# A change to a kernel

A Trainium2 kernel in Tile for eight cores. Each change is traced through the code before it is run; then its result is given, and at the end why.

## The inputs

From the reference program:

~~~python
kernel_name = 'mk_seq_preln_d1_jaxref_r8_4159b4'
~~~

The reference program's inputs, by name, type and shape, before any split over the cores:

~~~text
L0_attn_x: bfloat16 [8, 256, 256]
L0_attn_log_decay: bfloat16 [16]
L0_attn_Wq: bfloat16 [256, 256]
L0_attn_Wk: bfloat16 [256, 256]
L0_attn_Wv: bfloat16 [256, 256]
L0_attn_Wo: bfloat16 [256, 256]
L0_attn_Wg1: bfloat16 [256, 16]
L0_attn_Wg2: bfloat16 [16, 256]
L0_attn_norm_w: bfloat16 [256]
L0_ffn_router_w: bfloat16 [256, 8]
L0_ffn_gate_w: bfloat16 [8, 256, 512]
L0_ffn_up_w: bfloat16 [8, 256, 512]
L0_ffn_down_w: bfloat16 [8, 512, 256]
~~~

## The kernel

This version passes the check below.

~~~python
import concourse.bass as bass
from concourse import mybir
BF = mybir.dt.bfloat16
F32 = mybir.dt.float32
F16 = mybir.dt.float16
I32 = mybir.dt.int32
AF = mybir.ActivationFunctionType
ALU = mybir.AluOpType
AX = mybir.AxisListType
EPS = 1e-5
BIG = 16384.0
GROUP = [list(range(8))]
def input_shard_spec():
    return {"L0_attn_x": (("core_a", "core_b", "hbm"), None, None)}
def kernel(tc, ins, outs):
    nc = tc.nc
    V, S, G, T = nc.vector, nc.scalar, nc.gpsimd, nc.tensor
    out = outs[0]
    i = {k[3:]: v for k, v in ins.items()}
    with tc.sbuf_pool(name="sb", bufs=1) as sb, tc.psum_pool(name="ps", bufs=8) as pp, tc.manual_schedule():
        def st(shape, dt, name):
            return sb.tile(shape, dt, name=name)
        def pt(dt=F32):
            return pp.tile([128, 512 if dt == F32 else 1024], dt, name="ps", tag="ps")
        x = st([128, 2, 256], BF, "x")
        nc.sync.dma_start(out=x[:], in_=i["attn_x"][0].rearrange("(a p) d -> p a d", p=128))
        ldb = st([128, 16], BF, "ldb")
        nc.scalar.dma_start(out=ldb[:], in_=i["attn_log_decay"][:][None, :].broadcast_to([128, 16]))
        def wload(eng, name, cols):
            t = st([128, 2, cols], BF, "w_" + name)
            eng.dma_start(out=t[:], in_=i[name].rearrange("(k p) e -> p k e", p=128))
            return t
        wq = wload(nc.sync, "attn_Wq", 256)
        wk = wload(nc.sync, "attn_Wk", 256)
        wv = st([128, 2, 272], BF, "wv")
        nc.sync.dma_start(out=wv[:, :, 0:256], in_=i["attn_Wv"].rearrange("(k p) e -> p k e", p=128))
        nc.sync.dma_start(out=wv[:, :, 256:272], in_=i["attn_Wg1"].rearrange("(k p) e -> p k e", p=128))
        wg2 = st([16, 256], BF, "wg2")
        nc.sync.dma_start(out=wg2[:], in_=i["attn_Wg2"][:, :])
        wo = wload(nc.sync, "attn_Wo", 256)
        rw = wload(nc.sync, "ffn_router_w", 8)
        nw16 = st([128, 2], BF, "nw16")
        nc.sync.dma_start(out=nw16[:], in_=i["attn_norm_w"].rearrange("(a p) -> p a", a=2))
        gw = st([128, 8, 2, 512], BF, "gw")
        uw = st([128, 8, 2, 512], BF, "uw")
        dw = st([128, 8, 4, 256], BF, "dw")
        for e in range(8):
            nc.sync.dma_start(out=gw[:, e], in_=i["ffn_gate_w"][e].rearrange("(k p) f -> p k f", p=128))
            nc.sync.dma_start(out=uw[:, e], in_=i["ffn_up_w"][e].rearrange("(k p) f -> p k f", p=128))
            nc.sync.dma_start(out=dw[:, e], in_=i["ffn_down_w"][e].rearrange("(k p) f -> p k f", p=128))
        small = dict(allow_small_or_imprecise_dtypes=True)
        onesb = st([128, 512], BF, "onesb")
        V.memset(onesb[:], 1.0)
        scr = st([128, 2], F32, "scr")
        V.memset(scr[:], 0.0)
        def table(func):
            S.activation(scr[:, 1:2], scr[:, 0:1], func)
        def warm(n, cols=512):
            p = pt()
            for _ in range(n):
                T.matmul(p[:, 0:cols], lhsT=onesb[:, 0:128], rhs=onesb[:, 0:cols], start=True, stop=True)
        table(AF.Exp)
        warm(3)
        onesf = st([128, 128], F32, "onesf")
        V.memset(onesf[:], 1.0)
        meanw = st([128, 128], BF, "meanw")
        V.memset(meanw[:], 1.0 / 256.0)
        blk = st([128, 8, 16], F32, "blk")
        V.memset(blk[:], 1.0)
        mhalf = st([128, 2], F32, "mhalf")
        V.memset(mhalf[:], -0.5)
        epst = st([128, 2], F32, "epst")
        V.memset(epst[:, 0:1], EPS)
        V.memset(epst[:, 1:2], EPS * 306.25)
        idb = st([128, 128], BF, "idb")
        G.affine_select(out=idb[:], in_=onesb[:, 0:128], pattern=[[-1, 128]], compare_op=ALU.is_equal, fill=0.0, base=0, channel_multiplier=1)
        dif = st([128, 32], F32, "dif")
        G.iota(dif[:], pattern=[[4, 32]], base=0, channel_multiplier=-1, **small)
        V.tensor_scalar(dif[:], dif[:], -3.0, None, ALU.max)
        c03 = st([128, 4], F32, "c03")
        G.iota(c03[:], pattern=[[1, 4]], base=0, channel_multiplier=0, **small)
        c41 = st([128, 32], F32, "c41")
        G.iota(c41[:], pattern=[[4, 32]], base=1, channel_multiplier=0, **small)
        for c, b in ((1, 0), (-1, 15)):
            G.affine_select(out=blk[:], in_=blk[:], pattern=[[-16 * c, 8], [0, 16]], compare_op=ALU.is_ge, fill=0.0, base=b, channel_multiplier=c)
        idf = st([128, 128], F32, "idf")
        G.affine_select(out=idf[:], in_=onesf[:], pattern=[[-1, 128]], compare_op=ALU.is_equal, fill=0.0, base=0, channel_multiplier=1)
        vz = st([128, 2, 2, 8, 32], F32, "vz")
        V.memset(vz[:].rearrange("p a b c d -> p (a b c d)"), 0.0)
        xt = st([128, 2, 256], BF, "xt")
        pxt = pt(BF)
        for k in range(2):
            for t in range(2):
                T.transpose(pxt[:, 256 * k + 128 * t : 256 * k + 128 * t + 128], x[:, t, 128 * k : 128 * k + 128], idb[:])
        S.copy(xt[:].rearrange("p a b -> p (a b)"), pxt[:, 0:512])
        def ln_var(srcs, nm):
            mv = st([128, 2, 2], F32, "mv" + nm)
            bs = [st([128, 6], F32, f"bs{nm}{t}") for t in range(2)]
            for t in range(2):
                V.bn_stats(bs[t][:], srcs[t])
            for t in range(2):
                V.bn_aggr(mv[:, t], bs[t][:])
            return mv
        mv1 = ln_var([x[:, 0], x[:, 1]], "1")
        rstd = st([128, 2], F32, "rstd")
        V.tensor_scalar(rstd[:], mv1[:, :, 1], EPS, None, ALU.add)
        ee = st([128, 648], F32, "ee")
        dpa = ee[:, 0:512].rearrange("p (a b) -> p a b", a=16)
        dqa = ee[:, 512:576].rearrange("p (a b) -> p a b", a=16)
        qa = ee[:, 576:640].rearrange("p (a b) -> p a b", a=2)
        qb = ee[:, 640:648].rearrange("p (a b) -> p a b", a=2)
        def outer(eng, dst, l, r):
            n, m = dst.shape[1], dst.shape[2]
            eng.tensor_tensor(dst, l.unsqueeze(2).broadcast_to([128, n, m]), r.unsqueeze(1).broadcast_to([128, n, m]), ALU.mult)
        ldm = st([128, 2, 8], F32, "ldm")
        ldc = st([128, 2], F32, "ldc")
        outer(G, dpa[:, 0:8], ldb[:, 0:8], dif[:])
        G.tensor_tensor(ldm[:], ldb[:].rearrange("p (a b) -> p a b", a=2), blk[:, :, 0].unsqueeze(1).broadcast_to([128, 2, 8]), ALU.mult)
        outer(G, dqa, ldb[:], c03[:])
        G.tensor_tensor(rstd[:], rstd[:], mhalf[:], ALU.pow)
        S.activation(ee[:, 0:256], ee[:, 0:256], AF.Exp)
        outer(V, dpa[:, 8:16], ldb[:, 8:16], dif[:])
        V.tensor_reduce(ldc[:], ldm[:], AX.X, ALU.add)
        outer(V, qa, ldc[:], c41[:])
        outer(V, qb, ldc[:], c03[:])
        S.activation(ee[:, 256:648], ee[:, 256:648], AF.Exp)
        warm(1)
        pmean = pt()
        for k in range(2):
            T.matmul(pmean[:, 0:256], lhsT=meanw[:], rhs=xt[:, k, :], start=(k == 0), stop=(k == 1))
        xc = st([128, 2, 256], F32, "xc")
        xhi = st([128, 2, 256], BF, "xhi")
        xlo = st([128, 2, 256], BF, "xlo")
        for k in range(2):
            V.tensor_tensor(xc[:, k], xt[:, k], pmean[:, 0:256], ALU.subtract)
            S.copy(xhi[:, k], xc[:, k])
        for k in range(2):
            V.tensor_tensor(xlo[:, k], xc[:, k], xhi[:, k], ALU.subtract)
        table(AF.Silu)
        warm(2)
        pR = pt()
        rb = st([128, 256], F32, "rb")
        for t in range(2):
            T.matmul(pR[:, 128 * t : 128 * t + 128], lhsT=rstd[:, t : t + 1].broadcast_to([128, 128]), rhs=idf[:], start=True, stop=True)
        V.tensor_copy(rb[:], pR[:, 0:256])
        par = st([128, 2], F32, "par")
        V.tensor_reduce(par[:, 0:1], blk[:, 0::2, 0:1].rearrange("p a b -> p (a b)"), AX.X, ALU.add)
        V.tensor_reduce(par[:, 1:2], blk[:, 1::2, 0:1].rearrange("p a b -> p (a b)"), AX.X, ALU.add)
        pq = [pt(), pt()]
        pk = [pt(), pt()]
        def proj_qk(h):
            n = 0
            for k in range(2):
                for xx in (xhi, xlo):
                    for dst, w in ((pq[h], wq), (pk[h], wk)):
                        T.matmul(dst[:, 0:256], lhsT=w[:, k, 128 * h : 128 * h + 128], rhs=xx[:, k, :], start=(n == 0), stop=(n == 3))
                    n += 1
        def proj_tok(dst, w, t):
            n = 0
            for k in range(2):
                for xx in (xhi, xlo):
                    T.matmul(dst, lhsT=xx[:, k, 128 * t : 128 * t + 128], rhs=w[:, k, :], start=(n == 0), stop=(n == 3))
                    n += 1
        proj_qk(0)
        proj_qk(1)
        qT = st([128, 2, 256], F32, "qT")
        ks = st([128, 2, 256], F32, "ks")
        kTm = [st([128, 2, 256], F32, f"kT{j}") for j in range(2)]
        def scale_qk(h):
            V.tensor_tensor(qT[:, h], pq[h][:, 0:256], rb[:], ALU.mult)
            V.tensor_tensor(ks[:, h], pk[h][:, 0:256], rb[:], ALU.mult)
        def silu_qk(h):
            S.activation(qT[:, h], qT[:, h], AF.Silu)
            for j in range(2):
                S.activation(kTm[j][:, h], ks[:, h], AF.Silu, scale=par[:, j : j + 1])
        dm = st([128, 16, 128], F32, "dm")
        def dm_mul(eng, g):
            eng.tensor_tensor(
                dm[:, 2 * g : 2 * g + 2].rearrange("p h (a b) -> p h a b", b=4),
                dpa[:, 2 * g : 2 * g + 2].unsqueeze(3).broadcast_to([128, 2, 32, 4]),
                dqa[:, 2 * g : 2 * g + 2].unsqueeze(2).broadcast_to([128, 2, 32, 4]),
                ALU.mult,
            )
        def dm_sel(g):
            G.affine_select(out=dm[:, 2 * g : 2 * g + 2], in_=dm[:, 2 * g : 2 * g + 2], pattern=[[0, 2], [1, 128]], compare_op=ALU.is_ge, fill=0.0, base=0, channel_multiplier=-1)
        for g in range(4):
            dm_mul(G, g)
            dm_sel(g)
        scale_qk(0)
        silu_qk(0)
        scale_qk(1)
        silu_qk(1)
        for g in range(4, 8):
            dm_mul(V, g)
            dm_sel(g)
        pv = [pt(), pt()]
        proj_tok(pv[0][:, 0:272], wv, 0)
        scd = st([128, 16, 2, 128], F32, "scd")
        sc = {}
        def scores(h):
            sc[h] = [pt() for _ in range(4)]
            for j in range(2):
                for t in range(2):
                    for g in range(4):
                        T.matmul(
                            sc[h][g][:, 256 * j + 128 * t : 256 * j + 128 * t + 128],
                            lhsT=kTm[j][32 * g : 32 * g + 32, h, 128 * t : 128 * t + 128],
                            rhs=qT[32 * g : 32 * g + 32, h, 128 * t : 128 * t + 128],
                            start=True, stop=True, tile_position=(32 * g, 0),
                        )
        def decay(h, g, how):
            hd = 8 * h + 2 * g
            dmb = dm[:, hd : hd + 2].unsqueeze(2).broadcast_to([128, 2, 2, 128])
            s4 = sc[h][g][:].rearrange("p (j a b) -> p j a b", j=2, a=2)
            if how == "copy":
                S.copy(scd[:, hd : hd + 2], s4)
            elif how == "pool":
                G.tensor_tensor(scd[:, hd : hd + 2], scd[:, hd : hd + 2], dmb, ALU.mult)
            else:
                V.tensor_tensor(scd[:, hd : hd + 2], s4, dmb, ALU.mult)
        scores(0)
        decay(0, 3, "copy")
        decay(0, 3, "pool")
        proj_tok(pv[1][:, 0:272], wv, 1)
        pkt = pt()
        proj_tok(pkt[:, 0:256], wk, 0)
        decay(0, 0, "dve")
        g1 = st([128, 2, 16], F32, "g1")
        ktok = st([128, 16, 16], F32, "ktok")
        ktz = st([128, 2, 8, 32], F32, "ktz")
        G.memset(ktz[:].rearrange("p a b c -> p (a b c)"), 0.0)
        for t in range(2):
            vv = pv[t][:, 0:256].rearrange("p (a j c) -> p j a c", a=8, j=2)
            for j in range(2):
                S.activation(vz[:, t, j, :, 16 * j : 16 * j + 16], vv[:, j], AF.Silu, scale=rstd[:, t : t + 1])
            S.activation(g1[:, t], pv[t][:, 256:272], AF.Copy, scale=rstd[:, t : t + 1])
            if t == 0:
                S.activation(ktok[:], pkt[:, 0:256].rearrange("p (a b) -> p a b", a=16), AF.Silu, scale=rstd[:, 0:1])
        decay(0, 1, "dve")
        decay(0, 2, "dve")
        scores(1)
        for j in range(2):
            G.tensor_tensor(ktz[:, j, :, 16 * j : 16 * j + 16], ktok[:, j::2, :], dm[:, j::2, 127:128].broadcast_to([128, 8, 16]), ALU.mult)
        decay(1, 0, "dve")
        decay(1, 1, "dve")
        qd = st([128, 2, 128], F32, "qd")
        V.tensor_tensor(
            qd[:].rearrange("p h (a b) -> p h a b", b=4), qa.unsqueeze(3).broadcast_to([128, 2, 32, 4]), qb.unsqueeze(2).broadcast_to([128, 2, 32, 4]), ALU.mult
        )
        qdT = st([128, 2, 128], F32, "qdT")
        V.tensor_tensor(qdT[:], qT[:, :, 128:256], qd[:], ALU.mult)
        decay(1, 3, "copy")
        decay(1, 3, "pool")
        decay(1, 2, "dve")
        smk = st([128, 2, 128], F32, "smk")
        wg2f = st([16, 256], F32, "wg2f")
        og = st([128, 2, 256], F32, "og")
        sq = st([128, 2, 256], F32, "sq")
        on = st([128, 2, 256], F32, "on")
        rr = st([128, 2, 16], F32, "rr")
        rre = st([128, 2, 16, 16], F32, "rre")
        po = {}
        def o_T(h, *tt):
            if 0 in tt:
                po[h] = pt()
            for t in tt:
                if t == 1:
                    for g in range(4):
                        gs = slice(32 * g, 32 * g + 32)
                        T.matmul(po[h][gs, 128:256], lhsT=smk[gs, h, gs], rhs=qdT[gs, h], start=True, stop=False, tile_position=(32 * g, 32 * g), skip_group_check=True)
                for j in range(2):
                    for g in range(4):
                        T.matmul(
                            po[h][32 * g : 32 * g + 32, 128 * t : 128 * t + 128],
                            lhsT=vz[:, t, j, 4 * h + g, :],
                            rhs=scd[:, 8 * h + 2 * g + j, t],
                            start=(t == 0 and j == 0), stop=(j == 1), tile_position=(0, 32 * g), skip_group_check=True,
                        )
        def gate_o(h):
            V.scalar_tensor_tensor(og[:, h], th[:, h], 1.0, po[h][:, 0:256], ALU.add, ALU.mult)
            S.activation(sq[:, h], og[:, h], AF.Square)
        def rms(h):
            pms = pt()
            for t in range(2):
                T.matmul(pms[:, 8 * t : 8 * t + 8], lhsT=sq[:, h, 128 * t : 128 * t + 128], rhs=blks[:], start=True, stop=True)
            V.tensor_scalar(rr[:, h], pms[:, 0:16], EPS, None, ALU.add)
            V.reciprocal(rr[:, h], rr[:, h])
            S.activation(rre[:, h], rr[:, h].unsqueeze(2).broadcast_to([128, 16, 16]), AF.Sqrt)
        def norm_o(h):
            prb = pt()
            for t in range(2):
                T.transpose(prb[:, 128 * t : 128 * t + 128], rre[:, h, 8 * t : 8 * t + 8].rearrange("p a b -> p (a b)"), idf[:])
            V.scalar_tensor_tensor(on[:, h], og[:, h], nwh[:, h : h + 1], prb[:, 0:256], ALU.mult, ALU.mult)
        def project(t, h):
            ts = slice(128 * t, 128 * t + 128)
            T.matmul(px[t][:, 0:264], lhsT=on[:, h, ts], rhs=ro[:, h, :], start=False, stop=(h == 1))
        rx = st([128, 2, 272], BF, "rx")
        G.memset(rx[:, 0, 128:256], 0.0)
        G.memset(rx[:, 1, 0:128], 0.0)
        G.tensor_copy(rx[:, 0, 0:128], idb[:])
        G.tensor_copy(rx[:, 1, 128:256], idb[:])
        ro = st([128, 2, 264], F32, "ro")
        G.tensor_copy(ro[:, :, 0:256], wo[:])
        pr = pt()
        for k in range(2):
            T.matmul(pr[:, 0:8], lhsT=onesb[:, 0:128], rhs=rw[:, k, :], start=(k == 0), stop=(k == 1))
        pw = pt(BF)
        woT = st([128, 2, 256], BF, "woT")
        for e in range(2):
            for d in range(2):
                T.transpose(pw[:, 256 * e + 128 * d : 256 * e + 128 * d + 128], wo[:, d, 128 * e : 128 * e + 128], idb[:])
        S.copy(woT[:].rearrange("p a b -> p (a b)"), pw[:, 0:512])
        rcf = st([128, 2, 8], F32, "rcf")
        rm = st([128, 8], F32, "rm")
        V.tensor_scalar(rm[:], pr[:, 0:8], 1.0 / 256.0, None, ALU.mult)
        V.tensor_tensor(rcf[:], rw[:], rm[:].unsqueeze(1).broadcast_to([128, 2, 8]), ALU.subtract)
        V.tensor_copy(rx[:, :, 256:264], rcf[:])
        V.tensor_tensor(rx[:, :, 264:272], rcf[:], rx[:, :, 256:264], ALU.subtract)
        blks = st([128, 8], F32, "blks")
        V.tensor_scalar(blks[:], blk[:, :, 0], 1.0 / 64.0, None, ALU.mult)
        nwh = st([128, 2], F32, "nwh")
        V.tensor_scalar(nwh[:], nw16[:], 0.5, None, ALU.mult)
        S.copy(wg2f[:], wg2[:])
        pg1 = pt()
        g1T = st([16, 256], F32, "g1T")
        for t in range(2):
            T.transpose(pg1[0:16, 128 * t : 128 * t + 128], g1[:, t], idf[:])
        S.copy(g1T[:], pg1[0:16, 0:256])
        o_T(0, 0)
        pkv = pt()
        for h in range(2):
            for j in range(2):
                T.matmul(pkv[:, 128 * h : 128 * h + 128], lhsT=ktz[:, j, 4 * h : 4 * h + 4, :].rearrange("p a b -> p (a b)"), rhs=vz[:, 0, j, 4 * h : 4 * h + 4, :].rearrange("p a b -> p (a b)"), start=(j == 0), stop=(j == 1))
        S.copy(smk[:].rearrange("p a b -> p (a b)"), pkv[:, 0:256])
        pg = pt()
        th = st([128, 2, 256], F32, "th")
        for h in range(2):
            T.matmul(pg[:, 256 * h : 256 * h + 256], lhsT=wg2f[:, 128 * h : 128 * h + 128], rhs=g1T[:], start=True, stop=True)
            S.activation(th[:, h], pg[:, 256 * h : 256 * h + 256], AF.Tanh, scale=0.5)
        table(AF.Sqrt)
        o_T(0, 1)
        gate_o(0)
        w8 = st([128, 8], F32, "w8")
        G.iota(w8[:], pattern=[[-1, 8]], base=8, channel_multiplier=0, **small)
        ut = st([128, 128], BF, "ut")
        G.affine_select(out=ut[:], in_=onesb[:, 0:128], pattern=[[1, 128]], compare_op=ALU.is_gt, fill=0.0, base=0, channel_multiplier=-1)
        eb = st([128, 8], BF, "eb")
        G.iota(eb[:], pattern=[[256, 8]], base=0, channel_multiplier=0, **small)
        G.affine_select(out=eb[:], in_=eb[:], pattern=[[0, 8]], compare_op=ALU.is_equal, fill=0.0, base=0, channel_multiplier=1)
        iov = st([128, 8, 64], F16, "iov")
        G.iota(iov[:], pattern=[[256, 8], [1, 64]], base=0, channel_multiplier=0, **small)
        thr = st([128, 8, 3], F32, "thr")
        G.iota(thr[:], pattern=[[0, 8], [64, 3]], base=64, channel_multiplier=0, **small)
        ovv = st([128, 8, 3], F32, "ovv")
        G.iota(ovv[:], pattern=[[256, 8], [64, 3]], base=64 - int(BIG), channel_multiplier=0, **small)
        ove = st([128, 8, 3], F32, "ove")
        G.iota(ove[:], pattern=[[1, 8], [0, 3]], base=0, channel_multiplier=0, **small)
        one24 = st([128, 24], F32, "one24")
        G.memset(one24[:], 1.0)
        rms(0)
        pwr = pt()
        for d in range(2):
            n = 0
            for e in range(2):
                for j in range(2):
                    T.matmul(pwr[:, 8 * d : 8 * d + 8], lhsT=woT[:, e, 128 * d : 128 * d + 128], rhs=rx[:, e, 256 + 8 * j : 264 + 8 * j], start=(n == 0), stop=(n == 3))
                    n += 1
        V.tensor_copy(ro[:, :, 256:264], pwr[:, 0:16].rearrange("p (d e) -> p d e", d=2))
        o_T(1, 0, 1)
        gate_o(1)
        norm_o(0)
        px = [pt(), pt()]
        for t in range(2):
            ts = slice(128 * t, 128 * t + 128)
            for k in range(2):
                T.matmul(px[t][:, 0:264], lhsT=xt[:, k, ts], rhs=rx[:, k, 0:264], start=(k == 0), stop=False)
                T.matmul(px[t][:, 256:264], lhsT=xt[:, k, ts], rhs=rx[:, k, 264:272], start=False, stop=(k == 1), skip_group_check=True)
        rms(1)
        for t in range(2):
            project(t, 0)
        warm(3, 256)
        norm_o(1)
        warm(3, 256)
        for t in range(2):
            project(t, 1)
        mxz = st([128, 2], F32, "mxz")
        for t in range(2):
            V.tensor_reduce(mxz[:, t : t + 1], px[t][:, 256:264], AX.X, ALU.max)
        mv2 = ln_var([px[0][:, 0:256], px[1][:, 0:256]], "2")
        sd = st([128, 2], F32, "sd")
        sd17 = st([128, 2], F32, "sd17")
        S.activation(sd17[:], mv2[:, :, 1], AF.Sqrt, scale=306.25, bias=epst[:, 1:2])
        S.activation(sd[:], mv2[:, :, 1], AF.Sqrt, bias=epst[:, 0:1])
        warm(7, 256)
        mc = st([128, 2], F32, "mc")
        V.tensor_tensor(mc[:], mxz[:], sd17[:], ALU.min)
        t8 = st([128, 2, 8], F32, "t8")
        wm = st([128, 2], F32, "wm")
        oh = st([128, 2, 8], BF, "oh")
        for t in range(2):
            V.scalar_tensor_tensor(t8[:, t], px[t][:, 256:264], mc[:, t : t + 1], w8[:], ALU.is_ge, ALU.mult)
        rstd2 = st([128, 2], F32, "rstd2")
        V.reciprocal(rstd2[:], sd[:])
        V.tensor_reduce(wm[:], t8[:], AX.X, ALU.max)
        nb2 = st([128, 2], F32, "nb2")
        V.scalar_tensor_tensor(nb2[:], mv2[:, :, 0], -1.0, rstd2[:], ALU.mult, ALU.mult)
        for t in range(2):
            V.tensor_scalar(oh[:, t], w8[:], wm[:, t : t + 1], None, ALU.is_equal)
        hb = st([128, 2, 256], BF, "hb")
        x1 = st([128, 2, 256], F32, "x1")
        for t in range(2):
            S.activation(hb[:, t], px[t][:, 0:256], AF.Identity, scale=rstd2[:, t : t + 1], bias=nb2[:, t : t + 1])
        pc = pt()
        for t in range(2):
            c = pc[:, 8 * t : 8 * t + 8]
            T.matmul(c, lhsT=onesb[:, 0:128], rhs=eb[:], start=True, stop=False)
            if t == 1:
                T.matmul(c, lhsT=onesb[:, 0:128], rhs=oh[:, 0], start=False, stop=False)
            T.matmul(c, lhsT=ut[:], rhs=oh[:, t], start=False, stop=True)
        for t in range(2):
            T.matmul(pc[:, 16:24], lhsT=onesb[:, 0:128], rhs=oh[:, t], start=(t == 0), stop=(t == 1))
        warm(4, 256)
        sl = st([128, 2], F32, "sl")
        tr = st([128, 2, 8], F32, "tr")
        for t in range(2):
            V.scalar_tensor_tensor(tr[:, t], pc[:, 8 * t : 8 * t + 8], 0.0, oh[:, t], ALU.add, ALU.mult, accum_out=sl[:, t : t + 1])
        pm = st([128, 2, 704], BF, "pm")
        for t in range(2):
            V.tensor_scalar(pm[:, t, 0:512], iov[:].rearrange("p a b -> p (a b)"), sl[:, t : t + 1], None, ALU.is_equal)
        xs = st([128, 2, 704], BF, "xs")
        def dispatch(c0, c1):
            w = c1 - c0
            p = pt()
            for d in range(2):
                for t in range(2):
                    T.matmul(p[:, 256 * d : 256 * d + w], lhsT=hb[:, t, 128 * d : 128 * d + 128], rhs=pm[:, t, c0:c1], start=(t == 0), stop=(t == 1))
            S.copy(xs[:, 0, c0:c1], p[:, 0:w])
            V.tensor_copy(xs[:, 1, c0:c1], p[:, 256 : 256 + w])
        dispatch(0, 256)
        dispatch(256, 512)
        def overflow():
            fl = st([128, 24], F32, "fl")
            V.tensor_tensor(fl[:].rearrange("p (e r) -> p e r", r=3), pc[:, 16:24].unsqueeze(2).broadcast_to([128, 8, 3]), thr[:], ALU.is_gt)
            rk = st([128, 24], F32, "rk")
            V.tensor_tensor_scan(rk[:], one24[:], fl[:], 0.0, ALU.mult, ALU.add)
            gk = st([128, 24], F32, "gk")
            V.tensor_tensor(gk[:], rk[:], fl[:], ALU.mult)
            ob = st([128, 3], F32, "ob")
            oe = st([128, 3], F32, "oe")
            t24 = st([128, 6, 24], F32, "t24")
            for c in range(3):
                V.scalar_tensor_tensor(t24[:, c], gk[:], float(c + 1), ovv[:].rearrange("p e r -> p (e r)"), ALU.is_equal, ALU.mult, accum_out=ob[:, c : c + 1])
            for c in range(3):
                V.scalar_tensor_tensor(t24[:, 3 + c], gk[:], float(c + 1), ove[:].rearrange("p e r -> p (e r)"), ALU.is_equal, ALU.mult, accum_out=oe[:, c : c + 1])
            oei = st([128, 3], I32, "oei")
            V.tensor_copy(oei[:], oe[:])
            so = st([128, 2, 3], F32, "so")
            for t in range(2):
                V.tensor_scalar(so[:, t], ob[:], -1.0, sl[:, t : t + 1], ALU.mult, ALU.add)
            V.tensor_scalar(so[:], so[:], -BIG, None, ALU.add)
            for t in range(2):
                for c in range(3):
                    V.tensor_scalar(pm[:, t, 512 + 64 * c : 576 + 64 * c], iov[:, 0, :], so[:, t, c : c + 1], None, ALU.is_equal)
            dispatch(512, 704)
            return oei
        ys = st([128, 7, 256], BF, "ys")
        page = [(128 * k, 128) for k in range(4)] + [(512 + 64 * c, 64) for c in range(3)]
        def gate_up(k, experts):
            pgt = pt()
            pup = pt()
            for dst, w in ((pgt, gw), (pup, uw)):
                for j, e in enumerate(experts):
                    for m in range(4):
                        for kk in range(2):
                            wsel = w[:, e, kk, 128 * m : 128 * m + 128] if isinstance(e, int) else w[:, bass.ds(e, 1), kk, 128 * m : 128 * m + 128]
                            T.matmul(dst[:, 256 * j + 64 * m : 256 * j + 64 * m + 64], lhsT=wsel, rhs=xs[:, kk, page[k][0] + 64 * j : page[k][0] + 64 * j + 64], start=(kk == 0), stop=(kk == 1))
            n = 256 * len(experts)
            sg = sb.tile([128, 512], BF, name="sg", tag="sg", bufs=3)
            hh = sb.tile([128, 512], BF, name="hh", tag="hh", bufs=3)
            S.activation(sg[:, 0:n], pgt[:, 0:n], AF.Silu)
            V.tensor_tensor(hh[:, 0:n], pup[:, 0:n], sg[:, 0:n], ALU.mult)
            return hh
        def down(k, experts, hh):
            py = pt()
            for m in range(4):
                for j, e in enumerate(experts):
                    wsel = dw[:, e, m, :] if isinstance(e, int) else dw[:, bass.ds(e, 1), m, :]
                    T.matmul(py[64 * j : 64 * j + 64, 0:256], lhsT=hh[:, 256 * j + 64 * m : 256 * j + 64 * m + 64], rhs=wsel, start=(m == 0), stop=(m == 3), tile_position=(0, 64 * j), skip_group_check=True)
            w = 64 * len(experts)
            S.copy(ys[0:w, k], py[0:w, 0:256])
        pmT = st([128, 7, 256], BF, "pmT")
        def transposes(ks):
            p = pt(BF)
            for q, k in enumerate(ks):
                s0, w = page[k]
                for t in range(2):
                    T.transpose(p[0:w, 256 * q + 128 * t : 256 * q + 128 * t + 128], pm[:, t, s0 : s0 + w], idb[:])
            w = page[ks[0]][1]
            V.tensor_copy(pmT[0:w, ks[0] : ks[-1] + 1].rearrange("p a b -> p (a b)"), p[0:w, 0 : 256 * len(ks)])
        chunks = [[2 * k, 2 * k + 1] for k in range(4)]
        hh = {0: gate_up(0, chunks[0])}
        hh[1] = gate_up(1, chunks[1])
        oei = overflow()
        down(0, chunks[0], hh[0])
        hh[2] = gate_up(2, chunks[2])
        transposes([0, 1, 2, 3])
        down(1, chunks[1], hh[1])
        hh[3] = gate_up(3, chunks[3])
        for t in range(2):
            S.copy(x1[:, t], px[t][:, 0:256])
        pb = st([128, 2], F32, "pb")
        V.tensor_tensor(pb[:], mc[:], rstd2[:], ALU.mult)
        S.activation(pb[:], pb[:], AF.Tanh, scale=0.5)
        V.tensor_scalar(pb[:], pb[:], 0.5, 0.5, ALU.mult, ALU.add)
        transposes([4, 5, 6])
        down(2, chunks[2], hh[2])
        er = [nc.tensor.value_load(oei[0:1, c : c + 1], min_val=0, max_val=7) for c in range(3)]
        chunks += [[r] for r in er]
        hh[4] = gate_up(4, chunks[4])
        down(3, chunks[3], hh[3])
        hh[5] = gate_up(5, chunks[5])
        down(4, chunks[4], hh[4])
        hh[6] = gate_up(6, chunks[6])
        down(5, chunks[5], hh[5])
        down(6, chunks[6], hh[6])
        ob_t = [st([128, 256], BF, f"ob_t{t}") for t in range(2)]
        every = [st([128, 8, 256], BF, f"every{t}") for t in range(2)]
        pf = [pt(), pt()]
        for k in range(7):
            w = page[k][1]
            for t in range(2):
                T.matmul(pf[t][:, 0:256], lhsT=pmT[0:w, k, 128 * t : 128 * t + 128], rhs=ys[0:w, k], start=(k == 0), stop=(k == 6))
        for t in range(2):
            V.scalar_tensor_tensor(ob_t[t][:], pf[t][:, 0:256], pb[:, t : t + 1], x1[:, t], ALU.mult, ALU.add)
        with tc.collective(replica_groups=GROUP, shared_outs=[every[0][:], every[1][:]], sems=2) as cc:
            recv = cc.sems
            for t in range(2):
                cc.remote_dma_broadcast_einops(every[t][:], ob_t[t][:], remote_sem=recv[t], repeat="R p f -> S p R f")
            for t in range(2):
                cc.wait_inc(recv[t], 16, acquire=[every[t][:]])
                (nc.sync if t == 0 else nc.scalar).dma_start(out=out.rearrange("r (a p) d -> p a r d", p=128)[:, t], in_=every[t][:])
~~~

## The check

Each version is built for the chip and then run in the instruction-level simulator with its race detector on. The run must end, and the outputs must be finite and agree with the reference within bounds. A version can fail by a data race, a semaphore race, a deadlock, NaN or inf, wrong values, a read of memory that it has not written, or a refusal by the build. The simulator fills memory that was never written with NaN and refuses most reads of bytes that still belong to an earlier tile. Tile gives a tile its slot at its first write; tiles of one tag take their slots in the order in which the code first writes them, while other ready work may be reordered; a deadlock over slots is found when the kernel is built.

## Change 1, to the kernel above

~~~diff
--- before.py
+++ after.py
@@ -35,8 +35,11 @@
         wv = st([128, 2, 272], BF, "wv")
         nc.sync.dma_start(out=wv[:, :, 0:256], in_=i["attn_Wv"].rearrange("(k p) e -> p k e", p=128))
         nc.sync.dma_start(out=wv[:, :, 256:272], in_=i["attn_Wg1"].rearrange("(k p) e -> p k e", p=128))
-        wg2 = st([16, 256], BF, "wg2")
-        nc.sync.dma_start(out=wg2[:], in_=i["attn_Wg2"][:, :])
+        wg2 = st([48, 256], BF, "wg2")
+        g1s = st([48, 256], BF, "g1s")
+        V.memset(wg2[:], 0.0)
+        for r in (0, 32):
+            nc.sync.dma_start(out=wg2[r : r + 16, :], in_=i["attn_Wg2"][:, :])
         wo = wload(nc.sync, "attn_Wo", 256)
         rw = wload(nc.sync, "ffn_router_w", 8)
         nw16 = st([128, 2], BF, "nw16")
@@ -84,6 +87,8 @@
         for c, b in ((1, 0), (-1, 15)):
             G.affine_select(out=blk[:], in_=blk[:], pattern=[[-16 * c, 8], [0, 16]], compare_op=ALU.is_ge, fill=0.0, base=b, channel_multiplier=c)
         idf = st([128, 128], F32, "idf")
+        ktz = st([128, 2, 8, 32], F32, "ktz")
+        G.memset(ktz[:].rearrange("p a b c -> p (a b c)"), 0.0)
         G.affine_select(out=idf[:], in_=onesf[:], pattern=[[-1, 128]], compare_op=ALU.is_equal, fill=0.0, base=0, channel_multiplier=1)
         vz = st([128, 2, 2, 8, 32], F32, "vz")
         V.memset(vz[:].rearrange("p a b c d -> p (a b c d)"), 0.0)
@@ -105,8 +110,8 @@
         rstd = st([128, 2], F32, "rstd")
         V.tensor_scalar(rstd[:], mv1[:, :, 1], EPS, None, ALU.add)
         ee = st([128, 648], F32, "ee")
-        dpa = ee[:, 0:512].rearrange("p (a b) -> p a b", a=16)
-        dqa = ee[:, 512:576].rearrange("p (a b) -> p a b", a=16)
+        dpa = [ee[:, 0:256].rearrange("p (a b) -> p a b", a=8), ee[:, 320:576].rearrange("p (a b) -> p a b", a=8)]
+        dqa = ee[:, 256:320].rearrange("p (a b) -> p a b", a=16)
         qa = ee[:, 576:640].rearrange("p (a b) -> p a b", a=2)
         qb = ee[:, 640:648].rearrange("p (a b) -> p a b", a=2)
         def outer(eng, dst, l, r):
@@ -114,16 +119,16 @@
             eng.tensor_tensor(dst, l.unsqueeze(2).broadcast_to([128, n, m]), r.unsqueeze(1).broadcast_to([128, n, m]), ALU.mult)
         ldm = st([128, 2, 8], F32, "ldm")
         ldc = st([128, 2], F32, "ldc")
-        outer(G, dpa[:, 0:8], ldb[:, 0:8], dif[:])
+        outer(G, dpa[0], ldb[:, 0:8], dif[:])
         G.tensor_tensor(ldm[:], ldb[:].rearrange("p (a b) -> p a b", a=2), blk[:, :, 0].unsqueeze(1).broadcast_to([128, 2, 8]), ALU.mult)
         outer(G, dqa, ldb[:], c03[:])
         G.tensor_tensor(rstd[:], rstd[:], mhalf[:], ALU.pow)
-        S.activation(ee[:, 0:256], ee[:, 0:256], AF.Exp)
-        outer(V, dpa[:, 8:16], ldb[:, 8:16], dif[:])
+        S.activation(ee[:, 0:320], ee[:, 0:320], AF.Exp)
+        outer(V, dpa[1], ldb[:, 8:16], dif[:])
         V.tensor_reduce(ldc[:], ldm[:], AX.X, ALU.add)
         outer(V, qa, ldc[:], c41[:])
         outer(V, qb, ldc[:], c03[:])
-        S.activation(ee[:, 256:648], ee[:, 256:648], AF.Exp)
+        S.activation(ee[:, 320:648], ee[:, 320:648], AF.Exp)
         warm(1)
         pmean = pt()
         for k in range(2):
@@ -177,7 +182,7 @@
         def dm_mul(eng, g):
             eng.tensor_tensor(
                 dm[:, 2 * g : 2 * g + 2].rearrange("p h (a b) -> p h a b", b=4),
-                dpa[:, 2 * g : 2 * g + 2].unsqueeze(3).broadcast_to([128, 2, 32, 4]),
+                dpa[g // 4][:, 2 * (g % 4) : 2 * (g % 4) + 2].unsqueeze(3).broadcast_to([128, 2, 32, 4]),
                 dqa[:, 2 * g : 2 * g + 2].unsqueeze(2).broadcast_to([128, 2, 32, 4]),
                 ALU.mult,
             )
@@ -218,42 +223,13 @@
                 G.tensor_tensor(scd[:, hd : hd + 2], scd[:, hd : hd + 2], dmb, ALU.mult)
             else:
                 V.tensor_tensor(scd[:, hd : hd + 2], s4, dmb, ALU.mult)
-        scores(0)
-        decay(0, 3, "copy")
-        decay(0, 3, "pool")
-        proj_tok(pv[1][:, 0:272], wv, 1)
-        pkt = pt()
-        proj_tok(pkt[:, 0:256], wk, 0)
-        decay(0, 0, "dve")
-        g1 = st([128, 2, 16], F32, "g1")
-        ktok = st([128, 16, 16], F32, "ktok")
-        ktz = st([128, 2, 8, 32], F32, "ktz")
-        G.memset(ktz[:].rearrange("p a b c -> p (a b c)"), 0.0)
-        for t in range(2):
-            vv = pv[t][:, 0:256].rearrange("p (a j c) -> p j a c", a=8, j=2)
-            for j in range(2):
-                S.activation(vz[:, t, j, :, 16 * j : 16 * j + 16], vv[:, j], AF.Silu, scale=rstd[:, t : t + 1])
-            S.activation(g1[:, t], pv[t][:, 256:272], AF.Copy, scale=rstd[:, t : t + 1])
-            if t == 0:
-                S.activation(ktok[:], pkt[:, 0:256].rearrange("p (a b) -> p a b", a=16), AF.Silu, scale=rstd[:, 0:1])
-        decay(0, 1, "dve")
-        decay(0, 2, "dve")
-        scores(1)
-        for j in range(2):
-            G.tensor_tensor(ktz[:, j, :, 16 * j : 16 * j + 16], ktok[:, j::2, :], dm[:, j::2, 127:128].broadcast_to([128, 8, 16]), ALU.mult)
-        decay(1, 0, "dve")
-        decay(1, 1, "dve")
-        qd = st([128, 2, 128], F32, "qd")
-        V.tensor_tensor(
-            qd[:].rearrange("p h (a b) -> p h a b", b=4), qa.unsqueeze(3).broadcast_to([128, 2, 32, 4]), qb.unsqueeze(2).broadcast_to([128, 2, 32, 4]), ALU.mult
-        )
-        qdT = st([128, 2, 128], F32, "qdT")
-        V.tensor_tensor(qdT[:], qT[:, :, 128:256], qd[:], ALU.mult)
-        decay(1, 3, "copy")
-        decay(1, 3, "pool")
-        decay(1, 2, "dve")
-        smk = st([128, 2, 128], F32, "smk")
-        wg2f = st([16, 256], F32, "wg2f")
+        rx = st([128, 2, 272], BF, "rx")
+        ro = st([128, 2, 264], F32, "ro")
+        woT = st([128, 2, 256], BF, "woT")
+        rcf = st([128, 2, 8], F32, "rcf")
+        rm = st([128, 8], F32, "rm")
+        blks = st([128, 8], F32, "blks")
+        nwh = st([128, 2], F32, "nwh")
         og = st([128, 2, 256], F32, "og")
         sq = st([128, 2, 256], F32, "sq")
         on = st([128, 2, 256], F32, "on")
@@ -267,7 +243,7 @@
                 if t == 1:
                     for g in range(4):
                         gs = slice(32 * g, 32 * g + 32)
-                        T.matmul(po[h][gs, 128:256], lhsT=smk[gs, h, gs], rhs=qdT[gs, h], start=True, stop=False, tile_position=(32 * g, 32 * g), skip_group_check=True)
+                        T.matmul(po[h][gs, 128:256], lhsT=smk[gs, 32 * h : 32 * h + 32], rhs=qdT[gs, h], start=True, stop=False, tile_position=(32 * g, 32 * g), skip_group_check=True)
                 for j in range(2):
                     for g in range(4):
                         T.matmul(
@@ -277,7 +253,7 @@
                             start=(t == 0 and j == 0), stop=(j == 1), tile_position=(0, 32 * g), skip_group_check=True,
                         )
         def gate_o(h):
-            V.scalar_tensor_tensor(og[:, h], th[:, h], 1.0, po[h][:, 0:256], ALU.add, ALU.mult)
+            V.scalar_tensor_tensor(og[:, h], th[:, 256 * h : 256 * h + 256], 1.0, po[h][:, 0:256], ALU.add, ALU.mult)
             S.activation(sq[:, h], og[:, h], AF.Square)
         def rms(h):
             pms = pt()
@@ -294,52 +270,84 @@
         def project(t, h):
             ts = slice(128 * t, 128 * t + 128)
             T.matmul(px[t][:, 0:264], lhsT=on[:, h, ts], rhs=ro[:, h, :], start=False, stop=(h == 1))
-        rx = st([128, 2, 272], BF, "rx")
+        scores(0)
+        decay(0, 3, "copy")
+        proj_tok(pv[1][:, 0:272], wv, 1)
+        pkt = pt()
+        proj_tok(pkt[:, 0:256], wk, 0)
+        pr = pt()
+        for k in range(2):
+            T.matmul(pr[:, 0:8], lhsT=onesb[:, 0:128], rhs=rw[:, k, :], start=(k == 0), stop=(k == 1))
+        decay(0, 0, "dve")
+        g1 = st([128, 2, 16], F32, "g1")
+        ktok = st([128, 16, 16], F32, "ktok")
+        def silu_v(t):
+            vv = pv[t][:, 0:256].rearrange("p (a j c) -> p j a c", a=8, j=2)
+            for j in range(2):
+                S.activation(vz[:, t, j, :, 16 * j : 16 * j + 16], vv[:, j], AF.Silu, scale=rstd[:, t : t + 1])
+            S.activation(g1[:, t], pv[t][:, 256:272], AF.Copy, scale=rstd[:, t : t + 1])
+        silu_v(0)
+        S.activation(ktok[:], pkt[:, 0:256].rearrange("p (a b) -> p a b", a=16), AF.Silu, scale=rstd[:, 0:1])
+        S.activation(rm[:], pr[:, 0:8], AF.Copy, scale=1.0 / 256.0)
+        silu_v(1)
+        decay(0, 1, "dve")
+        decay(0, 2, "dve")
+        decay(0, 3, "pool")
+        scores(1)
+        for j in range(2):
+            V.tensor_tensor(ktz[:, j, :, 16 * j : 16 * j + 16], ktok[:, j::2, :], dm[:, j::2, 127:128].broadcast_to([128, 8, 16]), ALU.mult)
+        qd = st([128, 2, 128], F32, "qd")
+        G.tensor_tensor(
+            qd[:].rearrange("p h (a b) -> p h a b", b=4), qa.unsqueeze(3).broadcast_to([128, 2, 32, 4]), qb.unsqueeze(2).broadcast_to([128, 2, 32, 4]), ALU.mult
+        )
+        pg1 = pt()
+        for t in range(2):
+            T.transpose(pg1[0:16, 128 * t : 128 * t + 128], g1[:, t], idf[:])
+        S.copy(g1s[0:16], pg1[0:16, 0:256])
+        decay(1, 3, "copy")
+        decay(1, 0, "dve")
+        V.tensor_tensor(g1s[32:48], pg1[0:16, 0:256], g1s[0:16], ALU.subtract)
+        pkv = pt()
+        for h in range(2):
+            for g in range(4):
+                for j in range(2):
+                    T.matmul(
+                        pkv[32 * g : 32 * g + 32, 32 * h : 32 * h + 32], lhsT=ktz[:, j, 4 * h + g, :], rhs=vz[:, 0, j, 4 * h + g, :],
+                        start=(j == 0), stop=(j == 1), tile_position=(0, 32 * g), skip_group_check=True,
+                    )
+        smk = st([128, 64], F32, "smk")
+        S.copy(smk[:], pkv[:, 0:64])
+        o_T(0, 0)
+        pg = pt()
+        th = st([128, 512], F32, "th")
+        for h in range(2):
+            T.matmul(pg[:, 256 * h : 256 * h + 256], lhsT=wg2[:, 128 * h : 128 * h + 128], rhs=g1s[:], start=True, stop=True)
+        S.activation(th[:], pg[:], AF.Tanh, scale=0.5)
+        table(AF.Sqrt)
+        qdT = st([128, 2, 128], F32, "qdT")
+        V.tensor_tensor(qdT[:], qT[:, :, 128:256], qd[:], ALU.mult)
+        decay(1, 3, "pool")
+        decay(1, 1, "dve")
+        decay(1, 2, "dve")
         G.memset(rx[:, 0, 128:256], 0.0)
         G.memset(rx[:, 1, 0:128], 0.0)
         G.tensor_copy(rx[:, 0, 0:128], idb[:])
         G.tensor_copy(rx[:, 1, 128:256], idb[:])
-        ro = st([128, 2, 264], F32, "ro")
+        G.tensor_tensor(rcf[:], rw[:], rm[:].unsqueeze(1).broadcast_to([128, 2, 8]), ALU.subtract)
+        G.tensor_copy(rx[:, :, 256:264], rcf[:])
+        G.tensor_tensor(rx[:, :, 264:272], rcf[:], rx[:, :, 256:264], ALU.subtract)
         G.tensor_copy(ro[:, :, 0:256], wo[:])
-        pr = pt()
-        for k in range(2):
-            T.matmul(pr[:, 0:8], lhsT=onesb[:, 0:128], rhs=rw[:, k, :], start=(k == 0), stop=(k == 1))
+        o_T(0, 1)
+        gate_o(0)
         pw = pt(BF)
-        woT = st([128, 2, 256], BF, "woT")
         for e in range(2):
             for d in range(2):
                 T.transpose(pw[:, 256 * e + 128 * d : 256 * e + 128 * d + 128], wo[:, d, 128 * e : 128 * e + 128], idb[:])
+        o_T(1, 0, 1)
         S.copy(woT[:].rearrange("p a b -> p (a b)"), pw[:, 0:512])
-        rcf = st([128, 2, 8], F32, "rcf")
-        rm = st([128, 8], F32, "rm")
-        V.tensor_scalar(rm[:], pr[:, 0:8], 1.0 / 256.0, None, ALU.mult)
-        V.tensor_tensor(rcf[:], rw[:], rm[:].unsqueeze(1).broadcast_to([128, 2, 8]), ALU.subtract)
-        V.tensor_copy(rx[:, :, 256:264], rcf[:])
-        V.tensor_tensor(rx[:, :, 264:272], rcf[:], rx[:, :, 256:264], ALU.subtract)
-        blks = st([128, 8], F32, "blks")
         V.tensor_scalar(blks[:], blk[:, :, 0], 1.0 / 64.0, None, ALU.mult)
-        nwh = st([128, 2], F32, "nwh")
         V.tensor_scalar(nwh[:], nw16[:], 0.5, None, ALU.mult)
-        S.copy(wg2f[:], wg2[:])
-        pg1 = pt()
-        g1T = st([16, 256], F32, "g1T")
-        for t in range(2):
-            T.transpose(pg1[0:16, 128 * t : 128 * t + 128], g1[:, t], idf[:])
-        S.copy(g1T[:], pg1[0:16, 0:256])
-        o_T(0, 0)
-        pkv = pt()
-        for h in range(2):
-            for j in range(2):
-                T.matmul(pkv[:, 128 * h : 128 * h + 128], lhsT=ktz[:, j, 4 * h : 4 * h + 4, :].rearrange("p a b -> p (a b)"), rhs=vz[:, 0, j, 4 * h : 4 * h + 4, :].rearrange("p a b -> p (a b)"), start=(j == 0), stop=(j == 1))
-        S.copy(smk[:].rearrange("p a b -> p (a b)"), pkv[:, 0:256])
-        pg = pt()
-        th = st([128, 2, 256], F32, "th")
-        for h in range(2):
-            T.matmul(pg[:, 256 * h : 256 * h + 256], lhsT=wg2f[:, 128 * h : 128 * h + 128], rhs=g1T[:], start=True, stop=True)
-            S.activation(th[:, h], pg[:, 256 * h : 256 * h + 256], AF.Tanh, scale=0.5)
-        table(AF.Sqrt)
-        o_T(0, 1)
-        gate_o(0)
+        gate_o(1)
         w8 = st([128, 8], F32, "w8")
         G.iota(w8[:], pattern=[[-1, 8]], base=8, channel_multiplier=0, **small)
         ut = st([128, 128], BF, "ut")
@@ -366,9 +374,6 @@
                     T.matmul(pwr[:, 8 * d : 8 * d + 8], lhsT=woT[:, e, 128 * d : 128 * d + 128], rhs=rx[:, e, 256 + 8 * j : 264 + 8 * j], start=(n == 0), stop=(n == 3))
                     n += 1
         V.tensor_copy(ro[:, :, 256:264], pwr[:, 0:16].rearrange("p (d e) -> p d e", d=2))
-        o_T(1, 0, 1)
-        gate_o(1)
-        norm_o(0)
         px = [pt(), pt()]
         for t in range(2):
             ts = slice(128 * t, 128 * t + 128)
@@ -376,11 +381,12 @@
                 T.matmul(px[t][:, 0:264], lhsT=xt[:, k, ts], rhs=rx[:, k, 0:264], start=(k == 0), stop=False)
                 T.matmul(px[t][:, 256:264], lhsT=xt[:, k, ts], rhs=rx[:, k, 264:272], start=False, stop=(k == 1), skip_group_check=True)
         rms(1)
+        norm_o(0)
+        warm(4, 256)
         for t in range(2):
             project(t, 0)
-        warm(3, 256)
         norm_o(1)
-        warm(3, 256)
+        warm(4, 256)
         for t in range(2):
             project(t, 1)
         mxz = st([128, 2], F32, "mxz")
~~~

### Trace

**1. The diff hunk by hunk.**
- `wg2` becomes [48, 256] BF, is zeroed, and is filled by two DMAs at rows 0 and 32. `g1s` [48, 256] BF is new.
- `ktz` and its memset move up beside `idf`.
- `ee` is re-laid: `dpa` is a list of two views (0:256, 320:576) and `dqa` sits at 256:320. The two Exp calls cover 0:320 and 320:648, and `dm_mul` indexes `dpa[g // 4]`.
- The block after `decay` is moved and reordered. `rx`, `ro`, `woT`, `rcf`, `rm`, `blks` and `nwh` are declared earlier.
- `smk` becomes [128, 64], `th` becomes [128, 512], and `o_T` and `gate_o` index them accordingly.
- `pr`, `pg1` and `pkv` are issued earlier. `pkv` is now built from 32-wide tiles. The gate matmul uses `wg2` and `g1s`, and one Tanh covers 512 columns.
- `rcf`, the `rx` tail and the `ktz` products change engine; `qd` moves to Pool.
- `o_T(1, 0, 1)`, `gate_o(1)`, `norm_o(0)` and the warm counts move.

**2. The `ee` layout.** Do the views tile the buffer? The ranges are dpa[0] 0:256, dqa 256:320, dpa[1] 320:576, qa 576:640 and qb 640:648, with no overlap. Before the first Exp on 0:320, `outer(G, dpa[0], ...)` and `outer(G, dqa, ...)` have both been written. Before the second on 320:648, dpa[1], qa and qb are written by V. In `dm_mul`, g=0 gives dpa[0][:, 0:2], g=3 gives dpa[0][:, 6:8], g=4 gives dpa[1][:, 0:2] and g=7 gives dpa[1][:, 6:8]. `dqa` still carries all 16 heads. Every element gets exactly one Exp.

**3. `ktz`.** The Pool memset now precedes everything else that touches the tile. Later `V.tensor_tensor(ktz[:, j, :, 16 * j : 16 * j + 16], ktok..., dm...)` writes half of each 32 columns, and the memset supplies the other half. `ktok` and `dm` both start at partition 0, so the Vector page's differing-quadrant hazard does not arise.

**4. `pkv` and `smk`.** Is the new product the same block? The old code took the diagonal `smk[gs, h, gs]` of a 128x128 product, which is ktz(h,g)^T vz(h,g) summed over j. The new code writes it to rows 32g, columns 32h. For h=0, g=0: rows 0:32, columns 0:32, j=0 with start, j=1 without. For h=1, g=3: rows 96:128, columns 32:64. Each pair closes before the next start in that quadrant. The PSUM page says `first_mm` clears bits and not data, over the bank and the quadrants written, so the finished h=0 columns survive the h=1 start. The copy reads 64 columns, all 128 rows, all written. `o_T` reads `smk[gs, 32 * h : 32 * h + 32]`, which matches.

**5. `o_T` groups.** At t=1 the start=True matmul on columns 128:256 clears bits in the quadrant while columns 0:128 already hold finished sums. The following j=0 and j=1 matmuls add only on 128:256, whose bits were just set. The t=0 data is not accumulated again, so it stands.

**6. PSUM slots.** Eight banks, one tag. At `scores(0)` the live tiles are pv[0] and four score banks; pv[1], pkt and pr bring it to eight. `scores(1)` needs four: the sc[0] tiles are freed by the copy and the three V decays, and pv, pkt and pr by Activation reads. None of these readers waits on `scores(1)`. Next come pg1, pkv, po[0] and pg, making eight with sc[1]. Then pw, po[1], pms, pwr, px and pms again follow, with pg1, pkv, pg and the sc[1] banks read by earlier-issued instructions. No cycle appears.

**7. Names and order.** `rm` is written by Activation from `pr` before Pool forms `rcf`. `qd` is written by Pool before V forms `qdT`, and `qdT` precedes `o_T(0, 1)`. `blks` and `nwh` are written before `rms(0)` and `norm_o`. `decay(0, 3, "pool")` follows its copy. `rx` is complete before `pwr` and `px` read it. Pool touches no PSUM in any of these: `rcf` reads `rw` and `rm`, both in SBUF.

**8. The gate operand, writers of `wg2`.** `V.memset(wg2[:], 0.0)` covers rows 0:48. The DMAs for r=0 and r=32 write rows 0:16 and 32:48, and rows 16:32 stay 0.0. All 48 rows are written.

**9. The gate operand, writers of `g1s`.** Which rows have a writer? `S.copy(g1s[0:16], pg1[0:16, 0:256])` writes rows 0:16 with the BF rounding. `V.tensor_tensor(g1s[32:48], pg1[0:16, 0:256], g1s[0:16], ALU.subtract)` writes rows 32:48 with the residue; it has one PSUM and one SBUF input, within the PSUM page's limit of one PSUM tensor input. Both copies of Wg2 multiply hi and lo, so the arithmetic idea is sound. For rows 16:32 the only other line naming `g1s` before the read is its declaration, `g1s = st([48, 256], BF, "g1s")`. No memset names it; the memset beside it names `wg2` only.

**10. The read.** `T.matmul(pg[...], lhsT=wg2[:, 128 * h : 128 * h + 128], rhs=g1s[:], start=True, stop=True)` takes all 48 partitions of both operands. Rows 16:32 by 256 columns of `g1s` are read without ever having been written. Does the zero in `wg2` rows 16:32 close it? The simulator's fill there is NaN, and 0 times NaN is NaN, which contraction adds into every element of `pg`. The zeros would only hide finite garbage. From `pg` the NaN would go through Tanh into `th`, then `og`, `on` and `px`. The read happens at h=0, on every schedule.

**11. Weighing.** The arithmetic rearrangements, PSUM groups and slots close on their lines. One certain fault remains: the gate matmul reads 16 partitions of `g1s` that no instruction writes. It is met at the read itself, before the NaN it spreads reaches an output. The forecast is a failure by a read of never-written memory, with NaN as the neighbouring way the same fault could be reported.

Verdict before the run: it reads memory that it has not written, or goes out of bounds (chance of passing: 3 in 100).

### Result

The version read memory that it had not written, or went out of bounds.

~~~text
concourse.bass_interp.WorkerFailure: Worker process crashed during simulation: 1 (exit code 1), 2 (exit code 1), 3 (exit code 1), 4 (exit code 1), 5 (exit code 1), 6 (exit code 1), 7 (exit code 1), 8 (exit code 1)
Worker 1 raised RuntimeError: Attempt to read data for sbuf tensor g1s_114 (id: 12) accessed memory that's partially uninitialized
(The other workers' errors are in this exception's `raised`, and on stderr.)
~~~

## Trying a fix

Steps 9 and 10 found this fault. The message's `g1s_114` is `g1s`: rows 0:16 and 32:48 have writers, rows 16:32 have none, and the gate matmul reads all 48. A zero memset of the tile, beside the one of `wg2`, supplies them before both partial writes.

~~~diff
--- before.py
+++ after.py
@@ -39,4 +39,5 @@
         g1s = st([48, 256], BF, "g1s")
         V.memset(wg2[:], 0.0)
+        V.memset(g1s[:], 0.0)
         for r in (0, 32):
             nc.sync.dma_start(out=wg2[r : r + 16, :], in_=i["attn_Wg2"][:, :])
~~~

All 48 rows of `g1s` are now written before the gate matmul, and rows 16:32 contribute zero times zero. The memset starts at partition 0 and precedes the copy and the subtraction, which Tile orders after it by the overlapping bytes. No tile or bank is added. The remaining risk is a fault behind the first, in the reordered PSUM slots, the 32-wide `pkv` groups or the numerics of the hi and lo split, all of which trace clean. Chance of passing: 88 in 100.

The patched version passed the check.

The run confirms that with `V.memset(g1s[:], 0.0)` the version passes, values included; it was not run on a chip. The patch cures the fault: rows 16:32 now hold zeros in both operands. It gives up no part of the change and costs one more Vector instruction, which also zeroes 32 rows that are written again later. No other printed tile needs the same mend. The change's hunks passed together; none was tested alone.

## Why change 1 failed

The deciding rule is the check's own: a matmul's read must not touch bytes that were never written. A zero in the other operand does not exempt it, since a matmul reads each row of both operands that its access patterns name.

Before the change, the gate matmul read `g1T`, a 16-row tile that one copy wrote in full, against a 16-row `wg2f`. There was no gap between strips.

On a chip the outcome depends on leftover bytes: finite ones times 0.0 add nothing, while a NaN or inf pattern would spread through `pg`.

The trace in hindsight. Step 9 decided it by listing the writers of `g1s` row by row, and step 10 by following the full read and rejecting the zeros in `wg2` as an exemption. The first run settles step 11's open point: the read itself is reported, before any NaN reaches an output.

Recounted: the `ee` views come to 256 + 64 + 256 + 64 + 8 = 648, and the `pkv` blocks to 2 x 4 x 2 = 16 matmuls into 64 columns. The first run stopped at `g1s`, so it compared no output values. The patched version leaves the lines of steps 2, 4 and 5 as they are and its outputs agree with the reference within bounds, which bears out those steps as a whole. The slots of step 6 were already accepted by the first build, where a deadlock over slots is found, since that run reached simulation.

To carry over. When a matmul operand is stacked into partition strips with a gap, list the writers of every row of both operands; zeros in the gap of one do not cover unwritten rows of the other.
